# A change to a kernel

A Trainium2 kernel in raw Bass. Each change is traced through the code before it is run; then its result is given, and at the end why.

## The inputs

From the reference program:

~~~python
kernel_name = 'mk_macaron_d1_jaxref_r8_ae8249'
_drawn_inputs = setup_inputs
def setup_inputs(seed: int=0):
    np.random.seed(seed)
    _w = jnp.asarray
    def _L0_attn_setup():
        import jax, jax.numpy as jnp
        import numpy as np
        B, L, H, U = (4, 512, 128, 128)
        key = jax.random.key(seed)
        k0, k1, k2, k3 = jax.random.split(key, 4)
        inputs = jax.random.normal(k0, (B, L, H), dtype=jnp.float32)
        W_rkv = jax.random.normal(k1, (H, 3 * U), dtype=jnp.float32) / np.sqrt(H)
        b_rkv = jnp.zeros((3 * U,), dtype=jnp.float32)
        W_o = jax.random.normal(k2, (U, H), dtype=jnp.float32) / np.sqrt(U)
        b_o = jnp.zeros((H,), dtype=jnp.float32)
        r_min, r_max = (0.9, 0.999)
        u = jax.random.uniform(k3, (U,), dtype=jnp.float32)
        nu_log = jnp.log(-0.5 * jnp.log(u * (r_max ** 2 - r_min ** 2) + r_min ** 2))
        gamma_log = jnp.zeros((U,), dtype=jnp.float32)
        return {'inputs': inputs, 'W_rkv': W_rkv, 'b_rkv': b_rkv, 'W_o': W_o, 'b_o': b_o, 'nu_log': nu_log, 'gamma_log': gamma_log}
    _L0_attn_in = _L0_attn_setup()
    def _L0_ffn_setup():
        import jax, jax.numpy as jnp
        import numpy as np
        EPS = 1e-06
        N_EXPERTS = 8
        def _rms_norm(x, scale, eps=EPS):
            mean_sq = jnp.mean(x.astype(jnp.float32) ** 2, axis=-1, keepdims=True)
            s = scale.astype(jnp.float32) * jax.lax.rsqrt(mean_sq + eps)
            return x * s.astype(x.dtype)
        def _dist2(x, y):
            nx = jnp.sum(x ** 2, axis=-1)[..., :, None]
            ny = jnp.sum(y ** 2, axis=-1)[..., None, :]
            return nx + ny - 2.0 * (x @ y.T)
        key = jax.random.key(seed)
        ks = jax.random.split(key, 5)
        dim, hidden, E = (128, 256, N_EXPERTS)
        x = jax.random.normal(ks[0], (4, 256, dim), dtype=jnp.float32)
        scale = jnp.ones((dim,), dtype=jnp.float32)
        centroids = jax.random.normal(ks[1], (E, dim), dtype=jnp.float32)
        up_w = jax.random.normal(ks[2], (E, dim, hidden * 2), dtype=jnp.float32) * dim ** (-0.5)
        down_w = jax.random.normal(ks[3], (E, hidden, dim), dtype=jnp.float32) * hidden ** (-0.5)
        return {'x': x, 'scale': scale, 'centroids': centroids, 'up_w': up_w, 'down_w': down_w}
    _L0_ffn_in = _L0_ffn_setup()
    _d = {'L0_attn_inputs': _L0_attn_in['inputs'], 'L0_attn_W_rkv': _L0_attn_in['W_rkv'], 'L0_attn_b_rkv': _L0_attn_in['b_rkv'], 'L0_attn_W_o': _L0_attn_in['W_o'], 'L0_attn_b_o': _L0_attn_in['b_o'], 'L0_attn_nu_log': _L0_attn_in['nu_log'], 'L0_attn_gamma_log': _L0_attn_in['gamma_log'], 'L0_ffn_scale': _L0_ffn_in['scale'], 'L0_ffn_centroids': _L0_ffn_in['centroids'], 'L0_ffn_up_w': _L0_ffn_in['up_w'], 'L0_ffn_down_w': _L0_ffn_in['down_w']}
    _x0 = _d['L0_attn_inputs']
    _d['L0_attn_inputs'] = jax.random.normal(jax.random.fold_in(jax.random.key(seed), 1), (8, 512, 128), dtype=_x0.dtype)
    del _x0
    return _d
def setup_inputs(seed=0):
    import zlib
    import numpy as np
    out = dict(_drawn_inputs(seed))
    spreads = {'L0_attn_b_rkv': (0.0, 0.1),
     'L0_attn_b_o': (0.0, 0.1),
     'L0_attn_gamma_log': (0.0, 2.0),
     'L0_ffn_scale': (1.0, 0.2)}
    factors = {}
    for name, (base, spread) in spreads.items():
        noise = np.random.default_rng([zlib.crc32(name.encode()), seed]).standard_normal(out[name].shape)
        drawn = base * np.exp(spread * noise) if base else spread * noise
        out[name] = jnp.asarray(drawn.astype(out[name].dtype))
    for name, factor in factors.items():
        out[name] = (out[name] * factor).astype(out[name].dtype)
    return out
~~~

## The kernel

This version passes the check below. Parts that the changes do not touch are left out, as marked.

~~~python
import concourse.bass as bass
import numpy as np
from concourse import mybir
from contextlib import ExitStack
F32 = mybir.dt.float32
F32R = mybir.dt.float32r
BF16 = mybir.dt.bfloat16
I32 = mybir.dt.int32
ALU = mybir.AluOpType
ACT = mybir.ActivationFunctionType
AX = mybir.AxisListType
P = 128
B, L, D = 8, 512, 128
E, HID = 8, 256
TOKENS = B * L
TILES = TOKENS // P
BT = L // P
SLOT_TILES = TILES + E - 1
FFNS = 2
LN_EPS, RMS_EPS, DEN_EPS = 1e-5, 1e-6, 1e-6
ROUND = 1.5 * 2.0 ** 23
# ... lines 22 to 24 left out
HT_BUFS = 4
Y_AHEAD = 2
DOWN_LAG = 4
HID_BUFS = 3
OUT_GROUP = 3
OUT_BUFS = 2 * OUT_GROUP
OUT_GROUPS = SLOT_TILES // OUT_GROUP
X_GROUPS = 4
# ... lines 33 to 41 stand in the diff
    def __init__(self, engine, sem):
        self.engine, self.sem, self.n = engine, sem, 0
    def mark(self, instruction):
        instruction.then_inc(self.sem, 1)
        self.n += 1
        return self.n
    def after(self, n):
        self.engine.wait_ge(self.sem, n)
def macaron(nc, x_in, w_rkv, b_rkv, w_o, b_o, nu_log, gamma_log, ffn_scale, centroids, up_w, down_w, out):
    xn_dram = nc.dram_tensor("xn_scratch", (TOKENS, D), F32, kind="Internal").ap()
    slot_dram = nc.dram_tensor("slot_scratch", (SLOT_TILES * P, ROW_W), F32, kind="Internal").ap()
    y_dram = nc.dram_tensor("y_scratch", (SLOT_TILES * P, D), F32, kind="Internal").ap()
# ... lines 54 to 58 left out
    with ExitStack() as ctx:
        def sb(name, shape, dt=F32):
            return ctx.enter_context(nc.sbuf_tensor(name, shape, dt))
        def pb(name):
            return ctx.enter_context(nc.psum_tensor(name, [P, 512], F32))
        def sem(name):
            return ctx.enter_context(nc.semaphore(name))
        x_xn = sb("x_xn", [P, 2 * TILES * D])
        x = x_xn[:, 0:TILES * D].rearrange("p (t d) -> p t d", d=D)
        xn = x_xn[:, TILES * D:2 * TILES * D].rearrange("p (t d) -> p t d", d=D)
# ... lines 69 to 79 left out
        up_raw = sb("up_raw", [P, E, 2 * HID])
        down_raw = sb("down_raw", [P, E, 2, D])
        up_hi = sb("up_hi", [P, E * 2 * HID], F32R)
        up_lo = sb("up_lo", [P, E * 2 * HID], F32R)
# ... lines 84 to 102 left out
        lam_row = sb("lam_row", [P, L])
        ident = sb("ident", [P, P])
        ones_f = sb("ones_f", [P, TILES * E])
        ones_b = sb("ones_b", [P, P], BF16)
        not_before = sb("not_before", [P, P], BF16)
        iota_slot = sb("iota_slot", [P, P, X_TILES], BF16)
        iota_tile = sb("iota_tile", [P, SLOT_TILES, TILES], BF16)
# ... lines 110 to 131 stand in the diff
        alpha_a = sb("alpha_a", [P, BT])
        alpha_b = sb("alpha_b", [P, BT])
# ... lines 134 to 140 left out
        first_rows = [row_stats(f"first{g}", 1, X_TILES) for g in range(X_GROUPS)]
# ... lines 142 to 144 left out
        xn_t = sb("xn_t", [D, 2, L])
        score = sb("score", [P, E, TILES])
        best = sb("best", [P, TILES])
        code = sb("code", [P, E, TILES])
# ... lines 149 to 154 stand in the diff
        pos = sb("pos", [P, TILES])
        hi_f = sb("hi_f", [P, TILES])
        pos_i = sb("pos_i", [P, TILES], I32)
# ... lines 158 to 181 left out
        gk = up_raw[:, 4:6, :]
        kv = sb("kv", [P, L])
        u_kv = sb("u_kv", [P, 2, L])
        u_k = up_raw[:, 6:8, :]
        num = sb("num", [P, 2, L])
        den = sb("den", [P, L])
        den_r = sb("den_r", [P, 2, L])
# ... lines 189 to 191 left out
        up_ps = [pb(f"up_ps{i}") for i in range(2)]
        ht_ps = [pb(f"ht_ps{i}") for i in range(2)]
# ... lines 194 to 200 stand in the diff
        cols_loaded = sem("cols_loaded")
        attw_loaded = sem("attw_loaded")
        up_loaded = sem("up_loaded")
        down_loaded = sem("down_loaded")
        const_made = sem("const_made")
# ... lines 206 to 210 left out
        up_hi_ready = sem("up_hi_ready")
        up_lo_ready = sem("up_lo_ready")
        down_ready = sem("down_ready")
        dve_step = sem("dve_step")
# ... lines 215 to 226 left out
        base_ready = sem("base_ready")
# ... lines 228 to 243 left out
        ranks2_ready = sem("ranks2_ready")
        ranks2_read = sem("ranks2_read")
# ... lines 246 to 259 left out
        y_gathered = [sem(f"y_gathered{b}") for b in range(B)]
# ... lines 261 to 267 left out
        kv_ready = sem("kv_ready")
# ... lines 269 to 271 left out
        num_ready = sem("num_ready")
        den_ready = sem("den_ready")
# ... lines 274 to 279 stand in the diff
            if f == 0:
                engine.wait_ge(xn_ready, b + 1)
# ... lines 282 to 294 left out
        def _(sp):
# ... lines 296 to 303 left out
            sp.dma_start(up_raw[:, :, :], up_w.rearrange("e d h -> d e h")).then_inc(up_loaded, 16)
# ... lines 305 to 309 left out
            for b in range(B):
                xn_written(sp, 0, b)
                here = slice(BT * b, BT * (b + 1))
                sp.dma_start(xn_tiles[:, here, :], xn[:, here, :]).then_inc(xn_stored, 16)
            sp.wait_ge(rows_filled, 1)
            sp.dma_start(slot_tiles, empty_row[:, :].unsqueeze(1).to_broadcast([P, SLOT_TILES, ROW_W])).then_inc(prefilled, 16)
# ... lines 316 to 327 left out
        def _(pool):
# ... lines 329 to 332 left out
            step.mark(pool.memset(not_before[:, :], -1.0))
# ... lines 334 to 337 left out
            step.mark(pool.affine_select(out=not_before[:, :], in_=not_before[:, :], compare_op=ALU.is_ge, fill=0.0,
# ... lines 339 to 342 left out
            step.mark(pool.iota(iota_tile[:, :, :], [[1, SLOT_TILES], [0, TILES]], base=0, channel_multiplier=0, **low))
            step.mark(pool.iota(iota_part[:, :], [[0, 1]], base=1, channel_multiplier=1, **low))
# ... lines 345 to 350 stand in the diff
                pool.wait_ge(rows_ready, g + 1)
                r = first_rows[g]
                for i in range(2, X_TILES, BT):
# ... lines 354 to 362 stand in the diff
                                        ).then_inc(tile_gathered[j % GATHER_BUFS], 16)
            def scatter_rows(g):
                b0, b1 = GROUPS2[g]
                pool.wait_ge(pos2_ready, g + 1)
                xn_written(pool, 1, b1 - 1)
                pool.wait_ge(ab_ready, 2 * b1)
                for t in range(BT * b0, BT * b1):
# ... lines 370 to 380 stand in the diff
                pool.indirect_dma_start(out_rows, bass.IndirectOffsetOnAxis(ap=token, axis=0),
# ... lines 382 to 429 left out
        def _(act):
            step = Counter(act, act_step)
            act.preload_act_table_set("natural_log_exp_and_others")
            def columns():
                act.wait_ge(cols_loaded, 16 * 5)
                a = step.mark(nc.scalar.activation(col_tmp[:, 0:1], nu_c, ACT.Exp))
                nc.scalar.activation(col_tmp[:, 1:2], nu_c, ACT.Exp, bias=gam_c).then_inc(act_setup, 1)
                step.after(a)
                nc.scalar.activation(lam[:, :], col_tmp[:, 0:1], ACT.Exp, scale=-1.0).then_inc(act_setup, 1)
                nc.scalar.mul(neg_br[:, :], br_c, -1.0).then_inc(act_setup, 1)
            def transposed_copy(f, b):
# ... lines 441 to 444 left out
                nc.scalar.copy(xn_t[:, n % 2, :], (tr[1] if f else tr[n % 2])[:, :]).then_inc(xn_t_ready, 1)
            def base(t):
                b = t // BT
                xn_written(act, 0, b)
                last = nc.scalar.activation(x[:, t, :], x[:, t, :], ACT.Identity,
                                            bias=base_b[:, t:t + 1], scale=base_s[:, t:t + 1])
                if t % BT == BT - 1:
                    last.then_inc(base_ready, 1)
# ... lines 453 to 465 left out
            def experts(f):
# ... lines 467 to 473 left out
                def gate(j):
# ... lines 475 to 478 left out
                    nc.scalar.activation(silu[:, n % 2, :], up_ps[n % 2][:, HID:2 * HID], ACT.Silu).then_inc(silu_ready, 1)
                def h_copy(j):
# ... lines 481 to 484 left out
                    nc.scalar.copy(ht[:, n % HT_BUFS, :], ht_ps[n % 2][:, 0:2 * P]).then_inc(ht_ready, 1)
                x_hi(0)
                x_hi(1)
                for j in range(SLOT_TILES + 2):
# ... lines 489 to 494 left out
                    if f == 0 and j < TILES:
# ... lines 496 to 501 stand in the diff
                r = first_rows[g]
                for i in range(1, X_TILES, 2):
                    t = X_TILES * g + i
                    last = nc.scalar.activation(xn[:, t, :], x[:, t, :], ACT.Identity,
                                                bias=r["bias"][:, 1, i:i + 1], scale=r["val"][:, 1, i:i + 1])
                    if t % BT == BT - 1:
                        last.then_inc(xn_act_ready, 1)
                if g == 0:
                    act.wait_ge(cent_made, 1)
                    nc.scalar.activation(cent_sq[:, :], cent_t[:, :], ACT.Square).then_inc(cent_squared, 1)
# ... lines 512 to 521 stand in the diff
            token_parts()
            experts(0)
            act.preload_act_table_set("natural_log_exp_and_others")
            def keys(b):
                act.wait_ge(rkv_done, 3 * b + 1)
                if b >= 2:
                    act.wait_ge(kv_ready, b - 1)
# ... lines 529 to 540 left out
            def normalise(i):
                if i < B:
                    r = rows[i % 2]
                    act.wait_ge(rows_ready, X_GROUPS + i + 1)
                    if i >= 2:
                        act.wait_ge(xa_transposed, i - 1)
                    for t in range(BT):
                        last = nc.scalar.activation(xa[:, i % 2, t, :], x[:, BT * i + t, :], ACT.Identity,
                                                    bias=r["bias"][:, 0, t:t + 1], scale=r["val"][:, 0, t:t + 1])
                    last.then_inc(xa_ready, 1)
            def gamma_kv(b):
                act.wait_ge(kv_ready, b + 1)
# ... lines 553 to 555 left out
            def normalise_ffn(i):
                if DEPTH <= i < DEPTH + ACT_BATCHES:
                    r = rows[i % 2]
                    act.wait_ge(rows_ready, X_GROUPS + i + 1)
                    b = i - DEPTH
                    for t in range(BT):
                        last = nc.scalar.activation(rows_out[:, BT * b + t, 0:D], x[:, BT * b + t, :], ACT.Identity,
                                                    bias=r["bias"][:, 2, t:t + 1], scale=r["val"][:, 2, t:t + 1])
                    last.then_inc(xn_act_ready, 1)
            for i in range(B + DEPTH):
# ... lines 566 to 573 left out
                if i < B:
# ... lines 575 to 577 left out
                    nc.scalar.copy(xa_t[:, i % 2, :], tr[0][:, :]).then_inc(xa_t_ready, 1)
# ... lines 579 to 586 left out
        def _(dve):
# ... lines 588 to 626 left out
            def rows_9(r, t0, after):
# ... lines 628 to 632 left out
                if k > 1 and t0 is not None:
                    step.mark(v.tensor_scalar(alpha_a[:, :], r["val"][:, 1, :], 0.5, 1.0, ALU.mult, ALU.add))
                    ab = step.mark(v.tensor_tensor(alpha_b[:, :], r["arg"][:, 2, :], r["val"][:, 2, :], ALU.mult))
                    v.tensor_copy(rows_out[:, t0:t0 + n, BETA:BETA + 1], r["mean"][:, 1, :].unsqueeze(2)).then_inc(ab_ready, 1)
# ... lines 637 to 646 left out
            by_token = "p e t -> p t e"
            def choose(f, b0, b1):
                t0, n = BT * b0, BT * (b1 - b0)
                here = (slice(None), slice(None), slice(t0, t0 + n))
                near = best[:, t0:t0 + n]
                wide = near.unsqueeze(1).to_broadcast([P, E, n])
                dve.wait_ge(scored, B * f + b1)
                step.after(step.mark(v.tensor_tensor(
                    score[here].rearrange(by_token),
                    score_ps[f][b0][:, t0 * E:(t0 + n) * E].rearrange("p (t e) -> p t e", e=E),
                    cnorm[:, :].unsqueeze(1).to_broadcast([P, n, E]), ALU.subtract)))
                step.after(step.mark(v.tensor_reduce(near, score[here].rearrange(by_token), axis=AX.X, op=ALU.max)))
                step.after(step.mark(v.tensor_tensor(code[here], score[here], wide, ALU.is_ge)))
                step.after(step.mark(v.tensor_tensor(code[here], code[here], rank_code[here], ALU.mult)))
                step.after(step.mark(v.tensor_reduce(near, code[here].rearrange(by_token), axis=AX.X, op=ALU.max)))
                last = v.tensor_tensor(onehot[here], code[here], wide, ALU.is_equal)
                if f == 1:
                    last.then_inc(onehot2_ready, 1)
# ... lines 665 to 733 stand in the diff
                step.after(step.mark(v.scalar_tensor_tensor(started[:, :, :].rearrange("p g e -> p (g e)"), all_starts, iota_j[:, :],
# ... lines 735 to 740 stand in the diff
                csum2 = csum[:, :, :].rearrange("p e t -> p (e t)")
                slot2 = slot[:, :, :].rearrange("p e t -> p (e t)")
                step.after(step.mark(v.tensor_tensor_scan(csum2, within[:, :, :].rearrange("p e t -> p (e t)"), total, 0.0,
                                                          ALU.mult, ALU.add)))
                counted = step.mark(v.tensor_scalar(tiles_f[:, :], csum[:, :, TILES - 1], (P - 1) / 2, 1.0 / P,
                                                    ALU.add, ALU.mult))
                step.mark(v.tensor_tensor(slot2, csum2, rank_ps[:, 0:TILES * E], ALU.add))
                step.after(counted)
                step.after(step.mark(v.tensor_scalar(tiles_f[:, :], tiles_f[:, :], ROUND, ROUND, ALU.add, ALU.subtract)))
                step.after(step.mark(v.tensor_tensor_scan(tile_end[:, :], ones_f[:, 0:E], tiles_f[:, :], 0.0,
                                                          ALU.mult, ALU.add)))
                step.after(step.mark(v.tensor_tensor(tile_start[:, :], tile_end[:, :], tiles_f[:, :], ALU.subtract)))
# ... lines 753 to 756 left out
                part = step.mark(v.tensor_scalar(hi_f[:, :], pos[:, :], -(P - 1) / 2, 1.0 / P, ALU.add, ALU.mult))
# ... lines 758 to 760 left out
                v.scalar_tensor_tensor(lo[:, :], hi[:, :], -float(P), pos[:, :], ALU.mult, ALU.add).then_inc(lo_ready, 1)
                all_tiles = [P, SLOT_TILES, TILES]
                v.tensor_tensor(in_tile[:, :, :], iota_tile[:, :, :], hi[:, :].unsqueeze(1).to_broadcast(all_tiles),
                                ALU.is_equal).then_inc(in_tile_ready, 1)
                dve.wait_ge(in_tile_ready, f + 1)
                step.mark(v.tensor_tensor(tok_id[:, 0:SLOT_TILES, :], in_tile[:, :, :],
                                          iota_tok_tile[:, :].unsqueeze(1).to_broadcast(all_tiles), ALU.mult))
                dve.wait_ge(lo_ready, f + 1)
                for g in range(X_GROUPS):
                    v.tensor_tensor(in_slot[:, g, :, :], iota_slot[:, :, :],
                                    lo[:, X_TILES * g:X_TILES * (g + 1)].unsqueeze(1).to_broadcast([P, P, X_TILES]),
                                    ALU.is_equal).then_inc(in_slot_ready, 1)
# ... lines 773 to 778 stand in the diff
                v.tensor_scalar(src_tok[:, :], src_sum[:, :], -1.0, 0.0, ALU.add, ALU.max).then_inc(route_ready, 1)
                step.after(counted)
                step.after(step.mark(v.tensor_reduce(exp_f[:, :], past[:, :, :], axis=AX.X, op=ALU.add)))
                v.tensor_scalar(exp_i[:, :], exp_f[:, :], float(E - 1), None, ALU.min).then_inc(experts_ready, 1)
            def experts(f):
                def x_lo(j):
                    n = SLOT_TILES * f + j
                    dve.wait_ge(xt_hi_ready, n + 1)
                    v.scalar_tensor_tensor(xt_lo[:, n % XT_BUFS, :], tr[n % 2][:, 0:P], scale_c,
                                           xt_hi[:, n % XT_BUFS, :].bitcast(F32), ALU.mult, ALU.subtract
                                           ).then_inc(xt_lo_ready, 1)
                def hidden(j):
# ... lines 791 to 794 left out
                    v.tensor_tensor(hid[:, n % HID_BUFS, :], up_ps[n % 2][:, 0:HID], silu[:, n % 2, :], ALU.mult).then_inc(hid_ready, 1)
                def y_copy(j):
                    n = SLOT_TILES * f + j
                    dve.wait_ge(down_done, n + 1)
                    if f == 1:
                        dve.wait_ge(base2_ready, j + 1)
                        v.tensor_tensor(out_buf(j), y_ps[n % 2][:, 0:D], out_buf(j), ALU.add).then_inc(y_ready, 1)
# ... lines 802 to 806 left out
                    v.tensor_copy(y_out[:, s, :], y_ps[n % 2][:, 0:D]).then_inc(y_ready, 1)
# ... lines 808 to 816 left out
            def set_up():
                dve.wait_ge(pe_setup, 1)
                v.tensor_copy(cent_t[:, :], rank_ps[:, 0:E]).then_inc(cent_made, 1)
# ... lines 820 to 853 left out
            for r in rows:
                last = v.memset(r["stats"][:, :, :, :], 1.0)
# ... lines 856 to 860 left out
            for g in range(X_GROUPS):
                ahead = []
                def next_moments(n):
                    if g + 1 < X_GROUPS:
# ... lines 865 to 871 left out
            dve.wait_ge(const_made, 14)
            dve.wait_ge(pe_setup, 2)
# ... lines 874 to 879 stand in the diff
            first_room()
            dve.wait_ge(attw_loaded, 16 * (2 + BT))
            step.mark(v.tensor_copy(ones_r[:, :], ones_f[0:1, 0:P]))
            part = step.mark(v.tensor_copy(bo_hi[:, :], bo_row[:, :]))
# ... lines 884 to 892 stand in the diff
                r = rows[i % 2]
# ... lines 894 to 901 left out
                if s is not None:
# ... lines 903 to 909 left out
                if s is not None:
# ... lines 911 to 913 left out
                    v.scalar_tensor_tensor(kv[:, :], v_ps[s % 2][:, :], bv_c, k, ALU.add, ALU.mult).then_inc(kv_ready, 1)
                a = rows_2(r, a)
                if s is not None:
                    dve.wait_ge(kv_ready, s + 1)
# ... lines 918 to 947 left out
                if s is not None:
# ... lines 949 to 954 left out
                if i >= DEPTH + ACT_BATCHES:
                    b = i - DEPTH
                    dve.wait_ge(rows_ready, X_GROUPS + i + 1)
                    for t in range(BT):
# ... lines 959 to 973 stand in the diff
            choose(1, 7, 8)
            place(4)
# ... lines 976 to 978 left out
        def _(pe):
            mm = nc.tensor.matmul
            pe.wait_ge(const_made, 6)
            pe.wait_ge(cent_loaded, 16 * 2)
            nc.tensor.transpose(rank_ps[:, 0:E], cent[:, :], ident[0:E, 0:E]).then_inc(pe_setup, 1)
# ... lines 984 to 986 left out
            pe.wait_ge(const_made, 9)
            warm_up(ht_ps[1], 12)
            def xn_transpose(f, b):
# ... lines 990 to 995 left out
                for t in range(BT):
                    row = rows_out[:, BT * b + t, 0:D] if f else xn[:, BT * b + t, :]
                    last = nc.tensor.transpose((tr[1] if f else tr[n % 2])[:, t * P:(t + 1) * P], row, ident[:, :])
                last.then_inc(xn_transposed, 1)
            def score_batch(f, b):
                n = B * f + b
# ... lines 1002 to 1010 stand in the diff
                    last = mm(score_ps[f][b][:, k * E:(k + 1) * E], xn_t[:, n % 2, t * P:(t + 1) * P], cent_rhs[:, :],
                              start=True, stop=True)
                last.then_inc(scored, 1)
            def ranks(f):
                hot = onehot[:, :, :].rearrange("p e t -> p (e t)")
                pe.wait_ge(onehot_ready, f + 1)
                mm(rank_ps[:, 0:TILES * E], not_before[:, :], hot, start=True, stop=True)
                mm(rank_ps[:, TILES * E:2 * TILES * E], ones_b[:, :], hot, start=True, stop=True).then_inc(ranks_ready, 1)
                pe.wait_ge(tok_part_ready, f + 1)
                for t in range(TILES):
                    if t % X_TILES == 0:
                        pe.wait_ge(in_slot_ready, X_GROUPS * f + t // X_TILES + 1)
                    last = mm(tr[0][:, 0:2 * SLOT_TILES], in_slot[:, t // X_TILES, :, t % X_TILES], tok_id[:, :, t],
                              start=t == 0, stop=t == TILES - 1)
                last.then_inc(src_summed, 1)
            def ranks2(g):
                b0, b1 = GROUPS2[g]
# ... lines 1028 to 1039 stand in the diff
            def experts(f):
                expert = {}
# ... lines 1042 to 1047 left out
                def up(j):
# ... lines 1049 to 1053 left out
                    at = bass.ds(expert[j] * (2 * HID), 2 * HID)
                    mm(up_ps[n % 2][:, :], h, up_hi[:, at], start=True, stop=False)
                    mm(up_ps[n % 2][:, :], h, up_lo[:, at], start=False, stop=False)
                    mm(up_ps[n % 2][:, :], lo, up_hi[:, at], start=False, stop=True).then_inc(up_done, 1)
                    if j + 2 < SLOT_TILES:
                        expert[j + 2] = load_expert(f, j + 2)
                def h_t(j):
# ... lines 1061 to 1064 left out
                    for c in range(2):
                        last = nc.tensor.transpose(ht_ps[n % 2][:, c * P:(c + 1) * P], hid[:, n % HID_BUFS, c * P:(c + 1) * P],
                                                   ident[:, :])
                    last.then_inc(ht_transposed, 1)
                def down(j):
# ... lines 1070 to 1073 left out
                    for c in range(2):
                        at = bass.ds(expert[j] * (2 * D) + c * D, D)
                        last = mm(y_ps[n % 2][:, 0:D], ht[:, n % HT_BUFS, c * P:(c + 1) * P], down_half[:, at],
                                  start=c == 0, stop=c == 1)
                    last.then_inc(down_done, 1)
                pe.wait_ge(experts_ready, f + 1)
                warm_up(tr[0], 6)
                for j in range(2):
                    expert[j] = load_expert(f, j)
# ... lines 1083 to 1089 stand in the diff
                        up(j)
                    if j >= DOWN_LAG:
# ... lines 1092 to 1096 left out
            for b in range(B):
                xn_transpose(0, b)
                if b == 1:
                    pe.wait_ge(dve_setup, 2)
                    pe.wait_ge(cent_squared, 1)
                    mm(rank_ps[:, E:2 * E], ones_f[:, 0:P], cent_sq[:, :], start=True, stop=True).then_inc(pe_setup, 1)
# ... lines 1103 to 1108 left out
            def xa_transpose(b):
# ... lines 1110 to 1112 left out
                for t in range(BT):
                    last = nc.tensor.transpose(tr[0][:, t * P:(t + 1) * P], xa[:, b % 2, t, :], ident[:, :])
                last.then_inc(xa_transposed, 1)
            def project(b):
# ... lines 1117 to 1119 left out
                if b >= 2:
                    pe.wait_ge(kv_ready, b - 1)
                for i, bank in ((1, k_ps), (2, v_ps[b % 2]), (0, r_ps)):
                    mm(bank[:, :], wrkv[:, i * P:(i + 1) * P], xa_t[:, b % 2, :], start=True, stop=True).then_inc(rkv_done, 1)
            def att_out(b):
# ... lines 1125 to 1129 left out
                for t in range(BT):
                    last = mm(att_ps[:, t * D:(t + 1) * D], gate_t[:, b % 2, t * P:(t + 1) * P], wo[:, :], start=False, stop=t == BT - 1)
                last.then_inc(att_done, 1)
            pe.wait_ge(attw_loaded, 16 * (2 + BT))
            pe.wait_ge(dve_setup, 3)
            pe.wait_ge(y_gathered[0], 16 * BT)
            warm_up(tr[0], 12)
            for i in range(B + DEPTH):
# ... lines 1138 to 1143 left out
                if i < B:
# ... lines 1145 to 1153 stand in the diff
            score_batch(1, B - 1)
            ranks2(3)
# ... lines 1156 to 1172 left out
~~~

## The check

Each version is built for the chip and then run in the instruction-level simulator with its race detector on. The run must end, and the outputs must be finite and agree with the reference within bounds. A version can fail by a data race, a semaphore race, a deadlock, NaN or inf, wrong values, a read of memory that it has not written, or a refusal by the build. The simulator fills memory that was never written with NaN and refuses most reads of bytes that still belong to an earlier tile. The race detector takes semaphore waits and drains, with what follows from them, as order. Queue order serves between TensorE's matmuls and transposes, except in the row-tile case below; on another engine it does not order a compute instruction's write after an earlier compute instruction's read, whatever the distance. It also counts as data races, when nothing orders them, two engines on one PSUM bank and 32-partition quadrant, reads included; two matmuls from different row tiles of one tiling mode into one bank and quadrant; and two Pool instructions in which different Q7 cores both read or both write the same 16 partitions, the cores being counted from each operand's start partition. A wait on an engine's compute instruction covers its earlier compute instructions. Most reads of SBUF or PSUM bytes last written under another tensor's name are refused, padding included.

## Change 1, to the kernel above

~~~diff
--- before.py
+++ after.py
@@ -33,9 +33,11 @@
 X_TILES = TILES // X_GROUPS
 ACT_BATCHES = 5
 DEPTH = 5
+UP_CHUNKS = 4
+UP_CHUNK = E * 2 * HID // UP_CHUNKS
 ROW_W = 144
 ALPHA, BETA, TOKEN = D, D + 1, D + 2
-GROUPS2 = ((0, 3), (3, 5), (5, 6), (6, 7), (7, 8))
+GROUPS2 = ((0, 2), (2, 4), (4, 6), (6, 7), (7, 8))
 LOAD_TILES = 3
 LOADS = SLOT_TILES // LOAD_TILES
 class Counter:
@@ -110,22 +112,22 @@
         iota_tok_tile = sb("iota_tok_tile", [P, TILES], BF16)
         iota_j = sb("iota_j", [P, 1])
         n_groups = len(GROUPS2)
-        sizes = sorted({BT * (b1 - b0) for b0, b1 in GROUPS2})
-        within2 = {n: sb(f"within_{n}", [P, E, n]) for n in sizes}
         steps = sb("steps", [P, n_groups, E])
         starts = sb("starts", [P, n_groups, E])
         started = sb("started", [P, n_groups, E])
-        count = sb("count", [P, n_groups + 1, E])
         n_tiles = sb("n_tiles", [P, n_groups + 1, E])
         n_new = sb("n_new", [P, n_groups, E])
-        n_end = sb("n_end", [P, n_groups, E])
-        n_all = sb("n_all", [P, n_groups + 1])
-        off_old = sb("off_old", [P, n_groups + 1, E])
-        off_new = sb("off_new", [P, n_groups, E])
-        off_step = sb("off_step", [P, n_groups, E])
-        off_sel = sb("off_sel", [P, n_groups, E])
+        n_end = sb("n_end", [P, n_groups + 1, E])
+        lead = sb("lead", [P, n_groups, E])
+        lead_old = sb("lead_old", [P, n_groups + 1, E])
+        lead_step = sb("lead_step", [P, n_groups, E])
+        lead_sel = sb("lead_sel", [P, n_groups, E])
+        count = sb("count", [P, n_groups + 1, E])
+        offset = sb("offset", [P, n_groups + 1, E])
         room = sb("room", [P, n_groups + 1, E])
         past_room = sb("past_room", [P, E * TILES])
+        tile_part = sb("tile_part", [P, P], BF16)
+        half_tile = sb("half_tile", [P, E], BF16)
         pos2 = sb("pos2", [P, TILES], I32)
         exp2_f = sb("exp2_f", [P, 1])
         exp2_i = sb("exp2_i", [P, 1], I32)
@@ -149,6 +151,7 @@
         onehot = sb("onehot", [P, E, TILES], BF16)
         csum = sb("csum", [P, E, TILES])
         slot = sb("slot", [P, E, TILES])
+        up_flat = up_raw[:, :, :].rearrange("p e h -> p (e h)")
         tile_start = sb("tile_start", [P, E])
         tiles_f = sb("tiles_f", [P, E])
         tile_end = sb("tile_end", [P, E])
@@ -194,7 +197,9 @@
         y_ps = [pb(f"y_ps{i}") for i in range(2)]
         rank_ps = y_ps[1]
         score_ps = [[y_ps[0]] * 2 + [up_ps[0]] * 2 + [up_ps[1]] * 2 + [ht_ps[0], ht_ps[1]],
-                    [y_ps[0]] * 3 + [up_ps[0]] * 2 + [up_ps[1], ht_ps[0], y_ps[0]]]
+                    [y_ps[0]] * 2 + [up_ps[0]] * 2 + [up_ps[1]] * 2 + [y_ps[0], y_ps[1]]]
+        rank2_ps = ht_ps[0][:, 0:TILES * E]
+        count2_ps = ht_ps[0][:, TILES * E:TILES * E + E]
         r_ps, k_ps, v_ps, att_ps = up_ps[0], up_ps[1], (ht_ps[0], rank_ps), ht_ps[1]
         x_loaded = [sem(f"x_loaded{b}") for b in range(B)]
         cent_loaded = sem("cent_loaded")
@@ -274,6 +279,7 @@
         inv_ready = sem("inv_ready")
         gate_ready = sem("gate_ready")
         att_done = sem("att_done")
+        x1_ready = sem("x1_ready")
         x2_ready = sem("x2_ready")
         out_stored = sem("out_stored")
         def xn_written(engine, f, b):
@@ -345,6 +351,8 @@
             step.mark(pool.iota(iota_tok_tile[:, :], [[P, TILES]], base=0, channel_multiplier=0, **low))
             step.mark(pool.iota(rank_code[:, :, :], [[-1, E], [0, TILES]], base=E, channel_multiplier=0, **low))
             step.mark(pool.iota(iota_j[:, :], [[0, 1]], base=0, channel_multiplier=1, **low))
+            step.mark(pool.memset(tile_part[:, :], 1.0 / P))
+            step.mark(pool.memset(half_tile[:, :], (P - 1) / (2 * P)))
             step.after(step.mark(pool.memset(empty_row[:, :], 0.0)))
             pool.memset(empty_row[:, TOKEN:TOKEN + 1].bitcast(I32), TOKENS).then_inc(rows_filled, 1)
             for g in range(X_GROUPS):
@@ -354,9 +362,6 @@
                     t = X_TILES * g + i
                     pool.tensor_scalar(xn[:, t, :], x[:, t, :], r["val"][:, 1, i:i + 1], r["bias"][:, 1, i:i + 1],
                                        ALU.mult, ALU.add).then_inc(xn_pool_ready, 1)
-            pool.wait_ge(up_hi_ready, 1)
-            pool.tensor_tensor(up_lo[:, :], up_raw[:, :, :].rearrange("p e h -> p (e h)"),
-                               up_hi[:, :].bitcast(F32), ALU.subtract).then_inc(up_lo_ready, 1)
             def gather_x(j):
                 pool.indirect_dma_start(gathered[:, j % GATHER_BUFS, :], None, xn_dram,
                                         bass.IndirectOffsetOnAxis(ap=src_tok[:, j:j + 1], axis=0)
@@ -370,11 +375,9 @@
                     pool.indirect_dma_start(slot_dram, bass.IndirectOffsetOnAxis(ap=pos2[:, t:t + 1], axis=0),
                                             rows_out[:, t, :], None).then_inc(scattered, 16)
             def gather_y(t):
-                if t % BT == 0:
-                    pool.wait_ge(base_ready, t // BT + 1)
-                pool.indirect_dma_start(x[:, t, :], None, y_dram,
-                                        bass.IndirectOffsetOnAxis(ap=pos_i[:, t:t + 1], axis=0),
-                                        compute_op=ALU.add).then_inc(y_gathered[t // BT], 16)
+                pool.indirect_dma_start(xn[:, t, :], None, y_dram,
+                                        bass.IndirectOffsetOnAxis(ap=pos_i[:, t:t + 1], axis=0)
+                                        ).then_inc(y_gathered[t // BT], 16)
             def scatter_out(j):
                 pool.wait_ge(y_ready, SLOT_TILES + j + 1)
                 token = slot_rows2[:, j, TOKEN:TOKEN + 1].bitcast(I32)
@@ -496,6 +499,11 @@
                         base(j)
                     if f == 1 and j < SLOT_TILES:
                         base_rows(j)
+            def up_high(c):
+                if c == 0:
+                    act.wait_ge(up_loaded, 16)
+                at = slice(UP_CHUNK * c, UP_CHUNK * (c + 1))
+                nc.scalar.copy(up_hi[:, at], up_flat[:, at]).then_inc(up_hi_ready, 1)
             seed(0, first_rows[0])
             for g in range(X_GROUPS):
                 act.wait_ge(rows_ready, g + 1)
@@ -512,10 +520,13 @@
                 transposed_copy(0, 2 * g)
                 if g + 1 < X_GROUPS:
                     seed(g + 1, first_rows[g + 1])
+                if g == X_GROUPS - 1:
+                    up_high(0)
                 transposed_copy(0, 2 * g + 1)
-            columns()
-            act.wait_ge(up_loaded, 16)
-            nc.scalar.copy(up_hi[:, :], up_raw[:, :, :].rearrange("p e h -> p (e h)")).then_inc(up_hi_ready, 1)
+                if g == X_GROUPS - 2:
+                    columns()
+            for c in range(1, UP_CHUNKS):
+                up_high(c)
             act.wait_ge(down_loaded, 16)
             nc.scalar.mul(down_half[:, :], down_raw[:, :, :, :].rearrange("p e c d -> p (e c d)"), 0.5).then_inc(down_ready, 1)
             act.preload_act_table_set("silu_and_others")
@@ -665,69 +676,58 @@
                 elif b1 == B:
                     last.then_inc(onehot_ready, 1)
             def first_room():
-                step.mark(v.memset(count[:, 0, :], 0.0))
                 step.mark(v.memset(n_tiles[:, 0, :], 0.0))
-                step.mark(v.memset(n_all[:, 0:1], 0.0))
-                step.mark(v.memset(off_old[:, 0, :], 0.0))
+                step.mark(v.memset(n_end[:, 0, :], 0.0))
+                step.mark(v.memset(lead_old[:, 0, :], 0.0))
+                step.mark(v.memset(offset[:, 0, :], 0.0))
                 step.mark(v.memset(room[:, 0, :], 0.0))
-                step.mark(v.memset(steps[:, :, :], 1.0))
-                for n in sizes:
-                    last = step.mark(v.memset(within2[n][:, :, :], 1.0))
-                step.after(last)
-                step.mark(v.memset(steps[:, :, 0:1], 1.0 - E))
-                for n in sizes:
-                    last = step.mark(v.memset(within2[n][:, :, 0:1], 0.0))
-                step.after(last)
+                step.after(step.mark(v.memset(steps[:, :, :], 1.0)))
+                step.after(step.mark(v.memset(steps[:, :, 0:1], 1.0 - E)))
                 step.after(step.mark(v.memset(steps[:, 0, 0:1], 0.0)))
             def place(g):
                 b0, b1 = GROUPS2[g]
                 t0, n = BT * b0, BT * (b1 - b0)
                 tokens = slice(t0, t0 + n)
-                dve.wait_ge(ranks2_ready, g + 1)
-                ranks = rank_ps[:, 0:E * n]
-                totals = rank_ps[:, TILES * E:(TILES + n) * E]
-                flat, r, over = (a[:, E * t0:E * (t0 + n)] for a in (csum[:, :, :].rearrange("p e t -> p (e t)"),
-                                                                     slot[:, :, :].rearrange("p e t -> p (e t)"), past_room))
-                upto, r, over = (a.rearrange("p (e t) -> p e t", t=n) for a in (flat, r, over))
+                last = g == len(GROUPS2) - 1
+                ranks = rank2_ps[:, 0:E * n].rearrange("p (e t) -> p e t", t=n)
+                over, at = (a[:, E * t0:E * (t0 + n)].rearrange("p (e t) -> p e t", t=n)
+                            for a in (past_room, slot[:, :, :].rearrange("p e t -> p (e t)")))
                 def wide(a):
                     return a.unsqueeze(2).to_broadcast([P, E, n])
-                step.after(step.mark(v.tensor_tensor_scan(flat, within2[n][:, :, :].rearrange("p e t -> p (e t)"), totals, 0.0,
-                                                          ALU.mult, ALU.add)))
-                counted = step.mark(v.tensor_tensor(count[:, g + 1, :], count[:, g, :], upto[:, :, n - 1], ALU.add))
-                ranked = v.tensor_tensor(r, upto, ranks.rearrange("p (e t) -> p e t", t=n), ALU.add).then_inc(ranks2_read, 1)
-                step.after(counted)
-                part = step.mark(v.tensor_scalar(n_tiles[:, g + 1, :], count[:, g + 1, :], (P - 1) / 2, 1.0 / P, ALU.add, ALU.mult))
-                dve.wait_ge(ranks2_read, g + 1)
-                step.mark(v.tensor_tensor(over, r, wide(room[:, g, :]), ALU.is_ge))
+                dve.wait_ge(ranks2_ready, g + 1)
+                part = step.mark(v.tensor_scalar(n_tiles[:, g + 1, :], count2_ps, ROUND, ROUND, ALU.add, ALU.subtract))
+                step.mark(v.tensor_tensor(over, ranks, wide(room[:, g, :]), ALU.is_ge))
                 step.after(part)
-                part = step.mark(v.tensor_scalar(n_tiles[:, g + 1, :], n_tiles[:, g + 1, :], ROUND, ROUND, ALU.add, ALU.subtract))
-                offset = step.mark(v.tensor_tensor(r, r, wide(off_old[:, g, :]), ALU.add))
+                part = step.mark(v.tensor_tensor(n_new[:, g, :], n_tiles[:, g + 1, :], n_tiles[:, g, :], ALU.subtract))
+                step.mark(v.tensor_tensor(at, ranks, wide(offset[:, g, :]), ALU.add))
                 step.after(part)
-                step.after(step.mark(v.tensor_tensor(n_new[:, g, :], n_tiles[:, g + 1, :], n_tiles[:, g, :], ALU.subtract)))
-                step.after(step.mark(v.tensor_tensor_scan(n_end[:, g, :], ones_f[:, 0:E], n_new[:, g, :], 0.0, ALU.mult, ALU.add)))
-                part = step.mark(v.scalar_tensor_tensor(starts[:, g, :], n_end[:, g, :], n_all[:, g:g + 1], n_new[:, g, :],
-                                                        ALU.add, ALU.subtract))
-                step.mark(v.tensor_tensor(n_all[:, g + 1:g + 2], n_all[:, g:g + 1], n_end[:, g, E - 1:E], ALU.add))
+                part = step.mark(v.tensor_tensor_scan(n_end[:, g + 1, :], ones_f[:, 0:E], n_new[:, g, :], n_end[:, g, E - 1:E],
+                                                      ALU.mult, ALU.add))
+                v.tensor_scalar(count[:, g + 1, :], count2_ps, float(P), -(P - 1) / 2, ALU.mult, ALU.add).then_inc(ranks2_read, 1)
                 step.after(part)
-                part = step.mark(v.tensor_tensor(off_new[:, g, :], starts[:, g, :], n_tiles[:, g, :], ALU.subtract))
-                step.mark(v.scalar_tensor_tensor(room[:, g + 1, :], n_tiles[:, g + 1, :], float(P), count[:, g + 1, :],
-                                                 ALU.mult, ALU.subtract))
+                part = step.mark(v.tensor_tensor(lead[:, g, :], n_end[:, g + 1, :], n_tiles[:, g + 1, :], ALU.subtract))
+                step.mark(v.tensor_tensor(starts[:, g, :], n_end[:, g + 1, :], n_new[:, g, :], ALU.subtract))
                 step.after(part)
-                part = step.mark(v.scalar_tensor_tensor(off_new[:, g, :], off_new[:, g, :], float(P), count[:, g, :],
-                                                        ALU.mult, ALU.add))
-                step.mark(v.tensor_tensor(off_old[:, g + 1, :], off_old[:, g, :], upto[:, :, n - 1], ALU.add))
+                step.after(step.mark(v.tensor_tensor(lead_step[:, g, :], lead[:, g, :], lead_old[:, g, :], ALU.subtract)))
+                part = step.mark(v.scalar_tensor_tensor(over, over, float(P), wide(lead_step[:, g, :]), ALU.mult, ALU.mult))
+                if not last:
+                    step.mark(v.scalar_tensor_tensor(lead_sel[:, g, :], n_new[:, g, :], 0.0, lead_step[:, g, :], ALU.is_gt, ALU.mult))
                 step.after(part)
-                step.after(step.mark(v.tensor_tensor(off_step[:, g, :], off_new[:, g, :], off_old[:, g, :], ALU.subtract)))
-                step.after(step.mark(v.tensor_tensor(over, over, wide(off_step[:, g, :]), ALU.mult)))
-                step.after(step.mark(v.tensor_tensor(r, r, over, ALU.add)))
-                step.after(step.mark(v.tensor_tensor(r, r, onehot[:, :, tokens], ALU.mult)))
-                placed = step.mark(v.tensor_reduce(pos[:, tokens], r.rearrange(by_token), axis=AX.X, op=ALU.add))
-                if g + 1 < len(GROUPS2):
-                    step.after(step.mark(v.scalar_tensor_tensor(off_sel[:, g, :], n_new[:, g, :], 0.0, off_step[:, g, :],
-                                                                ALU.is_gt, ALU.mult)))
-                    step.after(step.mark(v.tensor_tensor(off_old[:, g + 1, :], off_old[:, g + 1, :], off_sel[:, g, :], ALU.add)))
-                else:
-                    step.after(placed)
+                part = step.mark(v.tensor_tensor(at, at, over, ALU.add))
+                if not last:
+                    dve.wait_ge(ranks2_read, g + 1)
+                    step.mark(v.scalar_tensor_tensor(room[:, g + 1, :], n_tiles[:, g + 1, :], float(P), count[:, g + 1, :],
+                                                     ALU.mult, ALU.subtract))
+                step.after(part)
+                part = step.mark(v.tensor_tensor(at, at, onehot[:, :, tokens], ALU.mult))
+                if not last:
+                    step.mark(v.tensor_tensor(lead_old[:, g + 1, :], lead_old[:, g, :], lead_sel[:, g, :], ALU.add))
+                step.after(part)
+                part = step.mark(v.tensor_reduce(pos[:, tokens], at.rearrange(by_token), axis=AX.X, op=ALU.add))
+                if not last:
+                    step.mark(v.scalar_tensor_tensor(offset[:, g + 1, :], lead_old[:, g + 1, :], float(P), count[:, g + 1, :],
+                                                     ALU.mult, ALU.add))
+                step.after(part)
                 v.tensor_copy(pos2[:, tokens], pos[:, tokens]).then_inc(pos2_ready, 1)
             def experts_of_slots():
                 all_starts = starts[:, :, :].rearrange("p g e -> p (g e)")
@@ -735,6 +735,10 @@
                                                             steps[:, :, :].rearrange("p g e -> p (g e)"), ALU.is_le, ALU.mult)))
                 step.after(step.mark(v.tensor_reduce(exp2_f[:, :], started[:, :, :].rearrange("p g e -> p (g e)"), axis=AX.X, op=ALU.add)))
                 v.tensor_scalar(exp2_i[:, :], exp2_f[:, :], float(E - 1), None, ALU.min).then_inc(experts_ready, 1)
+            def up_low(c):
+                dve.wait_ge(up_hi_ready, c + 1)
+                at = slice(UP_CHUNK * c, UP_CHUNK * (c + 1))
+                v.tensor_tensor(up_lo[:, at], up_flat[:, at], up_hi[:, at].bitcast(F32), ALU.subtract).then_inc(up_lo_ready, 1)
             def route(f):
                 dve.wait_ge(ranks_ready, f + 1)
                 total = rank_ps[:, TILES * E:2 * TILES * E]
@@ -773,6 +777,8 @@
                 counted = step.mark(v.tensor_tensor(
                     past[:, :, :], iota_tile[0:1, :, 0:E],
                     tile_end[0:1, :].unsqueeze(1).to_broadcast([1, SLOT_TILES, E]), ALU.is_ge))
+                up_low(2)
+                up_low(3)
                 dve.wait_ge(src_summed, f + 1)
                 step.after(step.mark(v.tensor_reduce(src_sum[:, :], tr[0][:, 0:2 * SLOT_TILES].rearrange("p (a s) -> p s a", a=2),
                                                      axis=AX.X, op=ALU.add)))
@@ -874,6 +880,8 @@
             step.after(step.mark(v.tensor_copy(cnorm[:, :], rank_ps[:, E:2 * E])))
             for b0, b1 in ((0, 2), (2, 4), (4, 6), (6, 7), (7, 8)):
                 choose(0, b0, b1)
+                if b1 in (6, 7):
+                    up_low(b1 - 6)
             route(0)
             experts(0)
             decay_row()
@@ -884,9 +892,15 @@
             step.after(part)
             v.tensor_tensor(bo_lo[:, :], bo_row[:, :], bo_hi[:, :].bitcast(F32), ALU.subtract).then_inc(dve_setup, 1)
             xv = x[:, :, :].rearrange("p t d -> p (t d)")
+            yv = xn[:, :, :].rearrange("p t d -> p (t d)")
             moments = Counter(dve, moments_ready)
             def attention_moments(b, tiles):
-                dve.wait_ge(y_gathered[b], 16 * BT)
+                if tiles[0] == 0:
+                    rows_b = slice(L * b, L * (b + 1))
+                    dve.wait_ge(y_gathered[b], 16 * BT)
+                    dve.wait_ge(base_ready, b + 1)
+                    v.tensor_tensor(xv[:, rows_b], xv[:, rows_b], yv[:, rows_b], ALU.add).then_inc(x1_ready, 1)
+                    dve.wait_ge(x1_ready, b + 1)
                 for t in tiles:
                     moments.mark(row_moments(rows[b % 2], 0, t, BT * b + t))
             for i in range(B + DEPTH):
@@ -959,15 +973,16 @@
                         last = v.tensor_scalar(rows_out[:, BT * b + t, 0:D], x[:, BT * b + t, :], r["val"][:, 2, t:t + 1],
                                                r["bias"][:, 2, t:t + 1], ALU.mult, ALU.add)
                     last.then_inc(xn_ready, 1)
+                if i == B:
+                    choose(1, 0, 2)
                 if i == B + 1:
-                    choose(1, 0, 3)
+                    place(0)
                 if i == B + 2:
-                    place(0)
+                    choose(1, 2, 4)
                 if i == B + 3:
-                    choose(1, 3, 5)
+                    place(1)
                 if i == B + 4:
-                    place(1)
-                    choose(1, 5, 6)
+                    choose(1, 4, 6)
             place(2)
             choose(1, 6, 7)
             place(3)
@@ -1002,9 +1017,9 @@
                 pe.wait_ge(xn_t_ready, n + 1)
                 if f and score_ps[f][b] in (r_ps, k_ps):
                     pe.wait_ge(rk_read, B)
-                if f and score_ps[f][b] is ht_ps[0]:
+                if f and score_ps[f][b] is y_ps[1]:
                     pe.wait_ge(kv_ready, B)
-                if f and b == B - 1:
+                if f and b == 6:
                     pe.wait_ge(onehot2_ready, 1)
                 for t in range(BT):
                     k = BT * b + t
@@ -1028,12 +1043,20 @@
                 n = BT * (b1 - b0)
                 pe.wait_ge(onehot2_ready, g + 1)
                 if g == 0:
-                    pe.wait_ge(kv_ready, B)
+                    pe.wait_ge(const_made, 16)
+                    pe.wait_ge(kv_ready, B - 1)
                 else:
                     pe.wait_ge(ranks2_read, g)
                 hot = onehot[:, :, BT * b0:BT * b1]
-                mm(rank_ps[:, 0:E * n], not_before[:, :], hot, start=True, stop=True)
-                mm(rank_ps[:, TILES * E:(TILES + n) * E], ones_b[:, :], hot, start=True, stop=True).then_inc(ranks2_ready, 1)
+                rank = rank2_ps[:, 0:E * n].rearrange("p (e t) -> p e t", t=n)
+                mm(rank, not_before[:, :], hot, start=True, stop=False)
+                for t in range(n):
+                    mm(rank[:, :, t:n], ones_b[:, :], hot[:, :, t:t + 1].to_broadcast([P, E, n - t]), start=False, stop=t == n - 1)
+                if g == 0:
+                    mm(count2_ps, tile_part[:, :], half_tile[:, :], start=True, stop=False)
+                for t in range(n):
+                    last = mm(count2_ps, tile_part[:, :], hot[:, :, t], start=False, stop=t == n - 1)
+                last.then_inc(ranks2_ready, 1)
             def load_expert(f, j):
                 return nc.values_load(exp2_i[j:j + 1, 0:1] if f else exp_i[0:1, j:j + 1], engines=(mybir.EngineType.PE,), min_val=0, max_val=E - 1,
                                       skip_runtime_bounds_check_because="a count of experts, cut at the last one")
@@ -1083,7 +1106,7 @@
                 x_t(0)
                 x_t(1)
                 warm_up(ht_ps[1], 3)
-                pe.wait_ge(up_lo_ready, 1)
+                pe.wait_ge(up_lo_ready, UP_CHUNKS)
                 pe.wait_ge(down_ready, 1)
                 for j in range(SLOT_TILES + DOWN_LAG):
                     if j < SLOT_TILES:
@@ -1145,9 +1168,9 @@
                     project(i)
                 if i > DEPTH:
                     score_batch(1, i - DEPTH - 1)
-                if i == B + 2:
+                if i == B + 1:
                     ranks2(0)
-                if i == B + 4:
+                if i == B + 3:
                     ranks2(1)
             xn_transpose(1, B - 1)
             ranks2(2)
~~~

### Trace

1. The hunks in order.
 - Constants: UP_CHUNKS=4 and UP_CHUNK=2048 are added. GROUPS2 becomes (0,2),(2,4),(4,6),(6,7),(7,8).
 - SBUF: `within2`, `n_all` and the `off_*` buffers go. `lead*`, `offset`, `tile_part`, `half_tile` and the view `up_flat` arrive.
 - PSUM: `score_ps[1]` is remapped. `rank2_ps` is columns 0..255 of `ht_ps[0]`, and `count2_ps` is columns 256..263 of that bank.
 - A semaphore `x1_ready` is added.
 - Pool: two more constants are made, the `up_lo` subtraction is removed, and `gather_y` writes `xn` plainly instead of adding into `x`.
 - ACT: `up_hi` is split into chunks and `columns()` moves.
 - DVE: `first_room` and `place` are rewritten, `up_low` is added, and `attention_moments` adds `xn` into `x`. The `choose`/`place` calls move.
 - PE: the waits in `score_batch` change, `ranks2` is rewritten, the `up_lo_ready` target becomes 4, and `ranks2(0)`/`ranks2(1)` move.

2. Space. The new SBUF buffers are small: `tile_part` is 256 bytes per partition, and the removed `within_*` buffers were together larger than that (E·n·4 bytes each, 384 for n=12). No space question arises.

3. Pool constants. `const_made` must reach 16 for `tile_part` and `half_tile`. `pe.wait_ge(const_made, 16)` sits in `ranks2(0)`, before both operands' first read. Earlier waits use 14 and less, and the two marks come after `iota_j`, so those targets are not displaced. The value (P-1)/(2P)=127/256 needs seven significant bits and 1/128 is a power of two, so bf16 holds both exactly.

4. `up_hi`/`up_lo`. ACT increments `up_hi_ready` per chunk, four in all. DVE waits `c + 1` in `up_low(c)`: chunk 0 after choose(0,4,6), chunk 1 after choose(0,6,7), chunks 2 and 3 in `route(0)`. Is there a cycle with the DVE queue? ACT's chunks 1 to 3 follow `transposed_copy(0,7)`, which needs PE transposes of normalised rows. DVE's moments and rows for all first groups come before the chooses, so nothing waits back. PE waits `up_lo_ready` 4, which DVE supplies before `experts(0)`. `up_low` could run again in a second `route`, but only `route(0)` is called. This closes.

5. `gather_y`. Pool now overwrites `xn`, and `base_ready` is no longer awaited there. DVE waits `y_gathered[b]` at 64 and `base_ready` at b+1 before `xv + yv`, then waits `x1_ready` before the moments read `x`. Elementwise in-place `x` with identical access patterns reads each element before writing it. Earlier readers of `xn` are the stores to `xn_tiles` and PE's transposes. The expert pass that produces `y_dram` starts from rows that both preceded. The lines that call `gather_y` are left out, so their waits are not judged.

6. Score banks, f=1. Batches 0 and 1 use `y_ps[0]`, batches 2 and 3 `up_ps[0]`, 4 and 5 `up_ps[1]`, 6 `y_ps[0]` again, 7 `y_ps[1]`. Batch 6 waits `onehot2_ready` 1, signalled at the end of choose(1,0,2), whose first step reads the bank. Batch 7 waits `kv_ready` B, because `v_ps[1]` is that bank. Batches 2 to 5 wait `rk_read` B. These close.

7. Schedule. score(1,0) issues at i=6 and score(1,1) at i=7, so choose(1,0,2) at i=8 has `scored` 10. `ranks2(0)` issues at i=9, as does place(0). score(1,3) issues at i=9, choose(1,2,4) runs at i=10, and `ranks2(1)` and place(1) are at i=11. No cycle appears. `ht_ps[0]` is `v_ps[0]`, last read for b=6, which gives `kv_ready` 7=B-1. That is exactly the wait of `ranks2(0)`.

8. `ranks2`, trip g=0, n=8. `mm(rank, not_before..., start=True, stop=False)` clears the bits of the whole bank and writes columns 0..63. The loop adds `ones_b` over `rank[:, :, t:n]`, where the bits are set, so it accumulates. Then `mm(count2_ps, tile_part, half_tile, start=True)` clears the bits again, but rank is finished and data stay. Eight `start=False` matmuls accumulate the counts. `count2_ps` = count0/128 + 127/256, which rounds to a ceiling. Correct.

9. Trip g=1. `count2_ps` is meant to continue from g=0: `if g == 0` guards its only `start=True`. But the rank matmul with `start=True` runs first, into the same bank `ht_ps[0]` on all four quadrants. The Trainium skill's PSUM page states that a `first_mm` matmul clears the bits of the entire 2 KiB bank in the quadrants it writes, even in bytes it does not write, and that a later matmul without the flag overwrites where the bit is clear. Does anything set the bits of columns 256..263 again? The rank matmuls touch only columns 0..63. So the first `mm(count2_ps, ..., start=False)` overwrites, and the seven after it add. `count2_ps` holds count1/128, with the earlier count and the half tile lost. Nothing reloads them.

10. Following it. With about 128 tokens per expert in group 1, `n_tiles[:, 2, :]` rounds to about 1 instead of a ceiling of about 256/128. `n_new` can be 0 or negative. `count[:, 2, :]` = count2·128 − 63.5 is a half integer below the true count. `offset[:, 2, :]` then places group 2 over slots already used. Groups 3 and 4 repeat the clear. With 512 tokens per group there, counts round to 0 or 1 tile per expert.

11. Size of the damage. `n_end` carries a telescoping sum of `n_new`, so it follows the last group's rounded counts: roughly 12 tiles after g=0, then about 8, 8, 4. 4096 tokens need at least 32 distinct tiles, so many `pos2` values collide. `scatter_rows` writes several tokens to one row of `slot_dram`, and the survivor's TOKEN alone remains.

12. At the output, `scatter_out` writes `out` by the token found in each row. A token whose row was overwritten is never written there. Unwritten memory holds NaN, so `out` has NaN rows, unless a left-out line fills `out`, and none printed does. Surviving tokens also meet wrong experts through `starts`.

13. Remaining operands. DVE reads one PSUM input per instruction in `place`, which is legal. `ranks2_read` is waited on by PE before the next group. The read of `ranks` by `at` precedes that increment's instruction on the same engine, so the wait covers it.

14. Weighing. The ordering changes close. The certain fault is the bank-wide clear at g=1, independent of schedule. By the PSUM page it raises no error by itself on the chip. Lost tokens should leave NaN rows in the output. Finite wrong values are the alternative if the output buffer starts filled, and a race among colliding scatters is a lesser possibility.

Verdict before the run: it produces NaN or inf (chance of passing: 10 in 100).

### Result

The version failed with a data race.

~~~text
RaceCondition: Single-core race (core 0)
READ(lead_old) without proper synchronization with prior op WRITE(lead_old) which is DVE instruction #566, but this READ is only synchronized with DVE instructions through #565.
Prior Instruction I-3147 : DVE TensorTensor out=[dt.float32@lead_old_set+8:[[48, 128], [1, 8]]] in=[dt.float32@lead_old_set:[[48, 128], [1, 8]], dt.float32@lead_sel_set:[[40, 128], [1, 8]]] op=AluOpType.add  update:S[dve_step]++1
Current Instruction I-3150 : DVE TensorScalarPtr out=[dt.float32@offset_set+8:[[48, 128], [1, 8]]] in=[dt.float32@lead_old_set+8:[[48, 128], [1, 8]], 128, dt.float32@count_set+8:[[48, 128], [1, 8]]] op0=AluOpType.mult reverse0=False op1=AluOpType.add reverse1=False apply_transpose=False is_tensor_scalar_addr=False is_scalar_tensor_tensor=True is_tensor_tensor_scan=False negate_second_output=False  update:S[dve_step]++1
~~~

## Trying a fix

The message: I-3150, the `offset` instruction, reads `lead_old` at +8, one row of E=8, so place(0). I-3147, DVE #566, wrote it; the wait reaches only #565. In `place`, the product `at * onehot` is `part`, #565; the `lead_old` addition behind it is marked but not kept. `step.after(part)` therefore waits for the product alone, and the rewritten `place` reads `lead_old` two instructions later. The repair must wait for the addition: making it `part` also covers the product. The other reads in `place` have their waits. Step 9's fault lies behind: at g=1 the rank `start=True` clears the bits of `count2_ps`. The count must be rebuilt per group, half tile first, over all tiles up to `BT * b1`, since both operands share one bank.

~~~diff
--- before.py
+++ after.py
@@ -722,5 +722,5 @@
                 part = step.mark(v.tensor_tensor(at, at, onehot[:, :, tokens], ALU.mult))
                 if not last:
-                    step.mark(v.tensor_tensor(lead_old[:, g + 1, :], lead_old[:, g, :], lead_sel[:, g, :], ALU.add))
+                    part = step.mark(v.tensor_tensor(lead_old[:, g + 1, :], lead_old[:, g, :], lead_sel[:, g, :], ALU.add))
                 step.after(part)
                 part = step.mark(v.tensor_reduce(pos[:, tokens], at.rearrange(by_token), axis=AX.X, op=ALU.add))
@@ -1053,8 +1053,7 @@
                 for t in range(n):
                     mm(rank[:, :, t:n], ones_b[:, :], hot[:, :, t:t + 1].to_broadcast([P, E, n - t]), start=False, stop=t == n - 1)
-                if g == 0:
-                    mm(count2_ps, tile_part[:, :], half_tile[:, :], start=True, stop=False)
-                for t in range(n):
-                    last = mm(count2_ps, tile_part[:, :], hot[:, :, t], start=False, stop=t == n - 1)
+                mm(count2_ps, tile_part[:, :], half_tile[:, :], start=True, stop=False)
+                for t in range(BT * b1):
+                    last = mm(count2_ps, tile_part[:, :], onehot[:, :, t], start=False, stop=t == BT * b1 - 1)
                 last.then_inc(ranks2_ready, 1)
             def load_expert(f, j):
~~~

The wait now names #566 and so covers #565. Each count starts from the half tile after the ranks are finished, so the bank-wide clear costs nothing, and `onehot2_ready` covers the earlier tiles, which no printed line rewrites. No semaphore count or buffer changes. The remaining risk is a second ordering fault in left-out lines, such as the waits before `gather_y` overwrites `xn`; that looks less likely than a pass. Chance of passing: 80 in 100.

The patched version passed the check.

The run confirms that the patched version passes; it was not run on a chip. The first edit cures the race; the reduce, which does not read `lead_old`, now waits for that addition too. The count edit was not tried alone, so no run proves it. "The count must be rebuilt" is too strong: a running sum in SBUF would also do. Tile matmuls per count become 8, 16, 24, 28 and 32.

## Why change 1 failed

The race detector counts waits, not queue order, for a DVE read after a write. Before the change each `off_old` write was followed by a wait on its own or a later mark before any read.

On a chip it is unclear: the Trainium skill's VectorE page finds the pipeline drain no protection for such a read, but in its measured cases one intervening op, here the reduce, removed the stale read.

The trace in hindsight. No step walked the `step.after` pairs of the rewritten `place`. Step 13 checked only PSUM operands and `ranks2_read`, yet step 14 says "The ordering changes close". The race is met at g=0, before the trace's fault at g=1.

Step 9's bank clear is a real second fault by the PSUM page. No run reached its effect, and the patched version does not have it: each group starts its count anew from the half tile.

Steps 11 and 12 were not put to the test: which rows survive, and whether any row of `out` stays unwritten, was not shown. The verdict of NaN or inf rested on them and named the wrong kind of failure. Step 11 also stops its tile list before the fifth group. Step 1 gives UP_CHUNK as 2048, but `E * 2 * HID // UP_CHUNKS` is 1024; the failure does not turn on it.

To carry over. When a DVE sequence interleaves side instructions with a main chain, list each write and check that some wait before its reader names the increment of that write or of a later compute instruction of the engine, on whichever semaphore, that an explicit drain stands between them, or that the order follows from other waits and drains, through another engine for instance, because a wait on the previous `part` misses a write marked after it.
